# A change to a kernel

A Trainium2 kernel in raw Bass. Each change is traced through the code before it is run; then its result is given, and at the end why.

## The inputs

From the reference program:

~~~python
kernel_name = 'mk_xattn_seq_d4_seqx_r2_28bf42'
~~~

The reference program's inputs, by name, type and shape:

~~~text
x: float32 [4, 1024, 512]
ctx_2048: float32 [4, 64, 1024]
mask_S_fk1: float32 [1024]
mask_S_fk0: float32 [1024]
L0_xattn_wq: float32 [512, 512]
L0_xattn_wk: float32 [1024, 128]
L0_xattn_wv: float32 [1024, 128]
L0_xattn_wo: float32 [512, 512]
L0_xattn_norm_w: float32 [512]
L1_xattn_Wq: float32 [512, 1024]
L1_xattn_Wk: float32 [1024, 1024]
L1_xattn_Wv: float32 [1024, 1024]
L1_xattn_Wo: float32 [1024, 512]
L1_xattn_bo: float32 [512]
L1_xattn_token_indices_A: int32 [2]
L1_xattn_token_indices_B: int32 [2]
L2_xattn_wq: float32 [512, 512]
L2_xattn_wk: float32 [1024, 128]
L2_xattn_wv: float32 [1024, 128]
L2_xattn_wo: float32 [512, 512]
L2_xattn_norm_w: float32 [512]
L3_xattn_Wq: float32 [512, 1024]
L3_xattn_Wk: float32 [1024, 1024]
L3_xattn_Wv: float32 [1024, 1024]
L3_xattn_Wo: float32 [1024, 512]
L3_xattn_bo: float32 [512]
L3_xattn_token_indices_A: int32 [2]
L3_xattn_token_indices_B: int32 [2]
~~~

## The kernel

This version passes the check below. Parts that the changes do not touch are left out, as marked.

~~~python
from contextlib import ExitStack
import numpy as np
import concourse.bass as bass
from concourse import mybir
F32 = mybir.dt.float32
F32R = mybir.dt.float32r
I32 = mybir.dt.int32
ALU = mybir.AluOpType
ACT = mybir.ActivationFunctionType
AX_X = mybir.AxisListType.X
P = 128
BATCH = 4
TOKENS = 1024
D = 512
DC = D // P
KEYS = 64
CTX = 1024
CC = CTX // P
HEADS = 16
KVH = 4
HD_G = D // HEADS
HK = HEADS * KEYS
KC = HK // P
BLK = 512
NBLK = TOKENS // BLK
TT = BLK // P
HALF = 512
HH = HALF // KEYS
STEPS = 8
PAIRS = 2
ITS = PAIRS * BATCH
G_SCALE = float(np.float32(1.0) / np.sqrt(np.float32(HD_G)))
M_SCALE = 0.125
SUPPRESS = 20.0
EPS = 1e-5
AUX = TT * NBLK * KEYS + DC
def bass_cross_attention_stack(nc, xT, ctxT, wkvM, wkvG, wqG, woG, wqM, woM, normw, bo, masks, idx, xs):
    ctx = ExitStack()
    with ctx:
        def sb(name, shape, dt=F32):
            return ctx.enter_context(nc.sbuf_tensor(name, shape, dt))
        def sem(name):
            return ctx.enter_context(nc.semaphore(name))
        sFM = nc.dram_tensor("s_fm", (PAIRS, KC, DC, P, BATCH, P), F32, kind="Internal").ap()
        sFN = nc.dram_tensor("s_fn", (PAIRS, BATCH, KC, P, D), F32, kind="Internal").ap()
        sKG = nc.dram_tensor("s_kg", (PAIRS, BATCH, 2, P, KEYS), F32, kind="Internal").ap()
        sVG = nc.dram_tensor("s_vg", (PAIRS, BATCH, KEYS, P), F32, kind="Internal").ap()
        sAux = nc.dram_tensor("s_aux", (PAIRS, P, AUX), F32, kind="Internal").ap()
# ... lines 49 to 52 left out
        X = [sb(f"x{b}", [P, DC, BLK]) for b in range(NBLK)]
# ... lines 54 to 64 left out
        ring = sb("ring", [P, 4, BLK])
        spare = sb("spare", [P, BLK])
        aux = sb("aux", [P, AUX])
        ident = sb("ident", [P, P])
        small = sb("small", [P, 64])
        tiny = sb("tiny", [P, 8])
        norms = sb("norms", [P, 2 * DC])
        inv = [small[:, 4:8], small[:, 8:12]]
        mhalf = small[:, 12:16]
        hmax = [small[:, 16:24], small[:, 56:64]]
        hsum = [small[:, 24:32], tiny[:, 0:8]]
        rsum = [small[:, 32:40], small[:, 40:48]]
        gscale = small[:, 49:53]
        ones = small[:, 48:49]
        bias = aux[:, 0:TT * NBLK * KEYS].rearrange("p (t k) -> p t k", k=KEYS)
        bout = aux[:, TT * NBLK * KEYS:AUX]
        def bank(name):
            return ctx.enter_context(nc.psum_tensor(name, [P, 512], F32))
        OB = [bank(f"OB{c}") for c in range(4)]
        TB = bank("TB")
        MX = bank("MX")
        SB = [bank(f"SB{i}") for i in range(2)]
        FB = [OB[2], OB[3], TB, MX]
        names = ("ctx_in cx_hi cx_lo w_hi w_lo made taken g_hi kv_hi f_hi f_lo folded ev_a ev_d "
                 "ld_w ws_scaled ws_hi ws_lo c_in c_norm "
                 "c_made c_f c_eq c_m1 c_m2 c_m3 c_both c_sel c_scale bias_a bias_b aux_st zero idented ld_vg "
                 "ld_kg ld_x0 ld_x1 ld_aux stored0 stored1 scores copied biased maxed evac "
                 "exped hsummed summed normed trans prodd pt_hi pt_lo mixed ot_hi ot_lo outd xnew xb_hi xb_lo_p xb_lo_d "
                 "qchunk qd q_hi q_lo x_hi x_lo x_sq rmsd sq_added powd invd fold_hi fa_lo fb_lo").split()
        S = {n: sem("s_" + n) for n in names}
        w_in = [sem(f"s_w_in{i}") for i in range(4)]
        f_in = [sem(f"s_f_in{i}") for i in range(4)]
        f_st = [sem(f"s_f_st{i}") for i in range(2)]
        wg_in = [sem(f"s_wg_in{i}") for i in range(2)]
        g_st = [sem(f"s_g_st{i}") for i in range(PAIRS)]
        ld_ring = [sem(f"s_ld_ring{i}") for i in range(4)]
        block = ctx.enter_context(nc.Block())
        cx = prob[0][:, 0:2, :].rearrange("p a (b n) -> p (a b) n", n=BATCH * KEYS)
        w32 = [prob[1][:, s, :].rearrange("p (c m) -> p c m", c=CC) for s in range(4)]
        wG = X[0][:, :, :].rearrange("p a n -> p (a n)").rearrange("p (s c m) -> p s c m", s=2, c=CC)
        cxhl = xhl[:, :, :, :].rearrange("p s a (b n) -> p s (a b) n", n=BATCH * KEYS)
        flatN = foldN[:, :, :, :].rearrange("p s c n -> p (s c n)")
        whl = [flatN[:, i * 2048:(i + 1) * 2048].rearrange("p (s c m) -> p s c m", s=2, c=CC) for i in range(4)]
        f32 = [X[1][:, i, :] for i in range(4)]
        fhl = [pT[:, i, :, :] for i in range(2)]
        bd = [foldM[:, :, i, 0:HALF] for i in range(2)]
        stK = [xqhl[:, lp, 0, :].rearrange("p (s n) -> p s n", s=2) for lp in range(PAIRS)]
        stV = [pF[:, lp, 0:2 * P].rearrange("p (h n) -> p h n", h=2) for lp in range(PAIRS)]
        kG4 = kG[:, :, :].rearrange("p s (j n) -> p s j n", j=KVH)
        cst = sqsum[:, 0:64]
        idxi = small[:, 56:64].bitcast(I32)
        GROUP = 3
        MASKED = 2 * PAIRS * KC
        AFTER = 3
        EARLY = MASKED - STEPS
        ALL = PAIRS * GROUP + MASKED
        def g_step(lp, i):
            return i if lp == 0 else GROUP + (AFTER + i + 1) + i
        def m_step(n):
            return GROUP + n + min(max(n - AFTER, 0), GROUP)
        def staged(n, o):
            if n % 2 == 0:
                return ring[:, o, :] if n < 8 else X[0][:, o, :]
            if n < EARLY:
                return prob[0][:, 2 + o // 2, (o % 2) * BLK:(o % 2 + 1) * BLK]
            return wraw[:, o, :]
        def pair(n, part, r):
            rows = slice(64 * r, 64 * r + 64)
            return bd[n % 2][rows, part, :].rearrange("p (b h k) -> p b h k", b=BATCH, h=2)[:, :, r, :]
        def t_bank(ph, t):
            return MX if ph in (0, 3) and t % 2 else TB
        def fold_part(i, part):
            if i < 8:
                return foldM[:, part, i % 4, (i // 4) * HALF:(i // 4 + 1) * HALF]
            return foldN[:, part, i - 8, :]
        @block.sync
        def _(sp):
# ... lines 142 to 144 left out
            def w_load(n):
                if n >= 4:
                    sp.wait_ge(S["w_lo"], n - 3)
                sp.dma_start(w32[n % 4], wkvM[n]).then_inc(w_in[n % 4], 16)
            def f_load(n):
                if n >= 4:
                    sp.wait_ge(S["f_lo"], n - 3)
                src = (wqM if n // KC % 2 == 0 else woM)[n // (2 * KC), n % KC]
                sp.dma_start(f32[n % 4], src).then_inc(f_in[n % 4], 16)
            def f_store(n):
                lp, t = n // (2 * KC), n % KC
                for o in range(4):
                    if o < 2:
                        sp.wait_ge(S["ev_a"], 2 * n + o + 1)
                    else:
                        sp.wait_ge(S["ev_d"], 2 * n + o - 1)
                    if n // KC % 2 == 0:
                        sp.dma_start(sFM[lp, t, o].rearrange("p b n -> p (b n)"), staged(n, o)).then_inc(f_st[n % 2], 16)
                    else:
                        sp.dma_start(sFN[lp, o, t], staged(n, o)).then_inc(f_st[n % 2], 16)
            def g_store(lp, i):
                sp.wait_ge(S["taken"], g_step(lp, i) + 1)
                if i == 0:
                    for b in range(BATCH):
                        sp.dma_start(sKG[lp, b].rearrange("s p k -> p s k"),
                                     stK[lp][:, :, b * KEYS:(b + 1) * KEYS].bitcast(F32)).then_inc(g_st[lp], 16)
                else:
                    sp.dma_start(sVG[lp, 2 * (i - 1):2 * i].rearrange("b k n -> (b k) n"),
                                 stV[lp][:, i - 1]).then_inc(g_st[lp], 16)
            def kg_load(it):
                for r in range(4):
                    sp.dma_start(kG4[32 * r:32 * r + 32, :, :, KEYS * r:KEYS * (r + 1)].bitcast(F32),
                                 sKG.rearrange("l b s (j d) k -> (l b) d s j k", d=HD_G)[it]).then_inc(S["ld_kg"], 16)
            def vg_load(it):
                for a in range(2):
                    for odd in range(2):
                        col = HD_G * (2 * odd + a)
                        sp.dma_start(vG[64 * a:64 * a + 64, odd::2, col:col + HD_G],
                                     sVG.rearrange("l b k (g d) -> (l b) k g d", d=HD_G)[it]).then_inc(S["ld_vg"], 16)
# ... lines 184 to 229 left out
            sp.wait_ge(f_st[0], 16 * 64)
            sp.dma_start(X[0][:, :, :], xT[0, 0]).then_inc(S["ld_x0"], 16)
            def body(it, lp, first, last):
                b = it - BATCH * lp
                nxt = (it + 1) // BATCH
                def x_of(blk):
                    return xs[it, blk] if lp else xT[it, blk]
                def ring_load(slot, src, *waits):
                    for name, count in waits:
                        sp.wait_ge(S[name], count)
                    sp.dma_start(ring[:, slot, :], src).then_inc(ld_ring[slot], 16)
                def half(hf, c):
                    return sFM[lp, 4 * hf:4 * hf + 4, c, :, b, :].rearrange("t p n -> p t n")
                def half_load(hf, c, *waits):
                    for name, count in waits:
                        sp.wait_ge(S[name], count)
                    sp.dma_start(ring[:, c, :].rearrange("p (t n) -> p t n", t=4), half(hf, c)).then_inc(ld_ring[c], 16)
                if not first:
                    sp.wait_ge(S["scores"], 32 * it - 16)
                    kg_load(it)
                    for c in range(DC):
# ... lines 251 to 254 left out
                    for c in range(DC):
                        half_load(0, c, ("x_lo", 8 * it + c + 1), ("x_sq", 8 * it + c + 1))
                    sp.wait_ge(S["stored0"], 16 * it)
                    sp.dma_start(X[0][:, :, :], x_of(0)).then_inc(S["ld_x0"], 16)
                    for c in range(DC):
                        ring_load(c, x_of(1)[:, c, :], ("fa_lo", 4 * it + c + 1))
                else:
                    for c in range(DC):
                        half_load(0, c, ("x_lo", c + 5), ("x_sq", c + 5))
                if first:
                    sp.wait_ge(S["aux_st"], 2 * 16)
                else:
                    sp.wait_ge(S["xnew"], 16 * it)
                sp.dma_start(aux[:, :], sAux[lp]).then_inc(S["ld_aux"], 16)
                if not first:
                    sp.wait_ge(S["stored1"], 16 * it)
                sp.dma_start(X[1][:, :, :], x_of(1)).then_inc(S["ld_x1"], 16)
                for c in range(DC):
                    if first:
                        half_load(1, c, ("fa_lo", c + 1))
                    else:
                        half_load(1, c, ("x_lo", 8 * it + c + 5), ("x_sq", 8 * it + c + 5))
                if not last:
# ... lines 278 to 281 left out
            for it in range(ITS):
                body(it, it // BATCH, it == 0, it == ITS - 1)
            sp.wait_ge(S["stored0"], 16 * ITS)
            sp.wait_ge(S["stored1"], 16 * (ITS - 1 + DC))
        @block.tensor
        def _(pe):
            def three(out, a_hi, a_lo, b_hi, b_lo, start, stop):
                pe.matmul(out, a_hi, b_hi, start=start, stop=False)
                pe.matmul(out, a_hi, b_lo, start=False, stop=False)
                return pe.matmul(out, a_lo, b_hi, start=False, stop=stop)
            pe.wait_ge(S["ctx_in"], 16)
            def g_made(lp, i):
# ... lines 294 to 298 left out
                for c in range(CC):
                    if i == 0:
                        last = pe.matmul(OB[step % 2][:, 0:BATCH * KEYS], wG[:, 0, c, :], cx[:, c, :],
                                         start=(c == 0), stop=(c == CC - 1))
                    else:
                        last = pe.matmul(OB[step % 2][:, 0:P], cx[:, c, (i - 1) * P:i * P], wG[:, 1, c, :],
                                         start=(c == 0), stop=(c == CC - 1))
# ... lines 306 to 318 left out
            def folding(n):
# ... lines 320 to 324 left out
                for o in range(4):
                    cut = slice(o * P, (o + 1) * P)
                    if n > 0 and o < 2:
                        pe.wait_ge(S["ev_a"], 2 * n + o - 1)
                    elif n > 0:
                        pe.wait_ge(S["ev_d"], 2 * n + o - 3)
                    if n // KC % 2 == 0:
                        last = three(FB[o][:, :], w[:, 0, cut], w[:, 1, cut], kv[:, 0, :], kv[:, 1, :], True, True)
                    else:
                        last = three(FB[o][:, :], kv[:, 0, cut], kv[:, 1, cut], w[:, 0, :], w[:, 1, :], True, True)
                    last.then_inc(S["folded"], 1)
# ... lines 336 to 345 left out
            def q_bound(it, ph, first):
                k = 4 * it + ph
                a = 2 * it + ph
                for c in range(DC):
                    if ph == 1 and c > 0:
                        if c == DC - 1:
                            mixing(it, 1, 0, first)
                        transposes(it, 1, c - 1, first)
                    elif c == DC - 1 and not first:
                        transposes(it, 0, 0, first)
                        transposes(it, 0, 1, first)
# ... lines 357 to 359 left out
                    for j in range(4):
                        if c == 0 and first:
                            if j == 0:
                                pe.wait_ge(S["taken"], ALL if ph else ALL - STEPS)
                            elif j == 2:
                                pe.wait_ge(S["ev_a"], 2 * MASKED if ph else 2 * EARLY)
                        elif c == 0:
                            pe.wait_ge(S["xnew"], 4 * (k - 2) + j + 1)
                        last = three(OB[j][:, :], wqo[:, 0, c, j * P:(j + 1) * P], wqo[:, 1, c, j * P:(j + 1) * P],
# ... lines 369 to 374 left out
                if ph == 1:
                    pe.wait_ge(S["copied"], 16 * it + 8)
                elif not first:
                    pe.wait_ge(S["biased"], 16 * it)
                for tt in range(TT):
                    last = pe.matmul(SB[1][:, tt:tt + 1], sqsum[:, tt * P:(tt + 1) * P], ones, start=True, stop=True)
                last.then_inc(S["qchunk"], 1)
            def transposes(it, ph, t, first, tail=False):
                k = 4 * it + ph
                pr = prob[(ph - 1) % 2]
                pe.wait_ge(S["normed"], 8 * (k - 1) + 4 * (t // 4) + 4)
                if first and ph == 1 and t == 0:
                    pe.wait_ge(S["ev_d"], 2 * MASKED)
                elif ph == 3 and t == 1:
                    pe.wait_ge(S["ot_lo"], 8 * it + 8)
                elif ph == 0:
                    pe.wait_ge(S["pt_lo"], 16 * it - 8 + max(t - 1, 0))
                elif ph == 3 and t > 1:
                    pe.wait_ge(S["pt_lo"], 16 * it + t - 1)
                elif ph == 1 and t == 0:
                    pe.wait_ge(S["pt_lo"], 16 * it)
                else:
                    pe.wait_ge(S["pt_hi"], 8 * (k - 1) + t)
                out = t_bank(ph, t)
                for tt in range(TT):
                    last = pe.transpose(out[:, tt * P:(tt + 1) * P], pr[:, tt, t * P:(t + 1) * P], ident[:, :])
                last.then_inc(S["trans"], 1)
            def open_out(it, ph, c, tail=False):
                k = 4 * it + ph
                if ph < 2 and not tail:
                    pe.wait_ge(S["q_lo"], 4 * (2 * it + ph) + c + 1)
                else:
                    pe.wait_ge(S["xnew"], 4 * (k - 2) + c + 1)
            def product(it, ph, t, first, tail=False):
# ... lines 409 to 420 left out
            def mixing(it, ph, j, first):
                k = 4 * it + ph
                pe.wait_ge(S["pt_hi"], 8 * (k - 1) + 2 * j + 2)
                if j == 0:
                    pe.wait_ge(S["ld_vg"], 64 * (it + 1))
                if j > 0 or ph == 2:
                    pe.wait_ge(S["ot_lo"], 4 * (2 * it + ph - 1) + j)
                for o in range(2):
                    half = slice(64 * o, 64 * o + 64)
                    last = pe.matmul(MX[half, :], vG[:, 2 * j + o, half], pF[:, o, :], start=True, stop=True)
                last.then_inc(S["mixed"], 1)
            def out_part(it, ph, j, part):
                a = 2 * it + ph - 1
                pe.wait_ge(S["ot_lo"], 4 * a + j + 1)
                if ph == 1 and part == 0:
                    pe.wait_ge(S["ws_lo"], 8 * it + 4 + j + 1)
                for c in (2 * part, 2 * part + 1):
                    if j == 0:
                        open_out(it, ph, c)
                    last = three(OB[c][:, :], wqo[:, 0, j, c * P:(c + 1) * P], wqo[:, 1, j, c * P:(c + 1) * P],
                                 oT[:, 0, j % 2, :], oT[:, 1, j % 2, :], j == 0, j == 3)
                    if j == 3:
                        last.then_inc(S["outd"], 1)
            def scores(it, ph, u, first):
                k = 4 * it + ph
                hf, tt = u // 4, u % 4
                if u >= 2 and ph < 2:
                    pe.wait_ge(S["copied"], 16 * it + 8 * ph + u - 1)
                elif u >= 2:
                    pe.wait_ge(S["biased"], 16 * it + 8 * (ph - 2) + u - 1)
                elif u == 1 and ph < 2:
                    pe.wait_ge(S["rmsd"], 2 * it + ph + 1)
                elif ph == 0 and not first:
                    pe.wait_ge(S["biased"], 16 * it - 1)
                elif ph in (1, 2):
                    pe.wait_ge(S["copied"], 16 * it + 8 * ph - 1 + u)
                elif ph == 3:
                    pe.wait_ge(S["biased"], 16 * it + 7 + u)
                out = SB[u % 2]
                tok = slice(tt * P, (tt + 1) * P)
                if ph < 2:
                    a = 2 * it + ph
                    if u == 0:
                        pe.wait_ge(S["ld_kg"], 64 * (it + 1))
                    for i in range(2):
                        j = 2 * hf + i
                        if tt == 0:
                            pe.wait_ge(S["q_lo"], 4 * a + j + 1)
                        last = three(out[:, i * 256:(i + 1) * 256], qT[:, 0, j, tok], qT[:, 1, j, tok],
                                     kG[:, 0, j * 256:(j + 1) * 256], kG[:, 1, j * 256:(j + 1) * 256], True, True)
                else:
                    e = 2 * it + ph - 2
                    for c in range(DC):
                        if u == 0:
                            pe.wait_ge(S["xb_lo_d" if c // 2 else "xb_lo_p"], 2 * e + c % 2 + 1)
                            pe.wait_ge(S["fa_lo"], 4 * it + c + 1)
                        if u == 4:
                            pe.wait_ge(S["fb_lo"], 12 * it + c + 1)
                        last = three(out[:, :], xhl[:, 0, c, tok], xhl[:, 1, c, tok],
                                     foldM[:, 0, c, hf * HALF:(hf + 1) * HALF], foldM[:, 1, c, hf * HALF:(hf + 1) * HALF],
                                     c == 0, c == DC - 1)
                last.then_inc(S["scores"], 1)
            def grouped_first(it):
                for u in range(STEPS):
                    scores(it, 0, u, True)
                    m_made(EARLY + u)
                    if u > 0:
                        folding(EARLY + u - 1)
                folding(MASKED - 1)
            def grouped_masked(it, tail=False):
                for u in range(STEPS):
                    if u % 2 == 0 and u > 0:
                        transposes(it, 0, u, False, tail)
                        transposes(it, 0, u + 1, False, tail)
                    if u > 0:
                        product(it, 0, u - 1, False, tail)
                    if not tail:
                        scores(it, 0, u, False)
                product(it, 0, KC - 1, False, tail)
            def grouped_grouped(it, first):
                scores(it, 1, 0, first)
                for u in range(1, STEPS - 2):
                    if u % 2 == 0:
                        mixing(it, 1, u // 2, first)
                    transposes(it, 1, u + 2, first)
                    scores(it, 1, u, first)
                    out_part(it, 1, (u - 1) // 2, (u - 1) % 2)
                mixing(it, 1, 3, first)
                scores(it, 1, STEPS - 2, first)
                scores(it, 1, STEPS - 1, first)
                transposes(it, 2, 0, first)
                out_part(it, 1, 3, 0)
                out_part(it, 1, 2, 1)
                out_part(it, 1, 3, 1)
            def masked_grouped(it, first):
                transposes(it, 2, 1, first)
                scores(it, 2, 0, first)
                for u in range(1, STEPS - 1):
                    if u % 2 == 1:
                        mixing(it, 2, u // 2, first)
                    transposes(it, 2, u + 1, first)
                    if u >= 2:
                        out_part(it, 2, (u - 2) // 2, u % 2)
                    scores(it, 2, u, first)
                mixing(it, 2, 3, first)
                out_part(it, 2, 2, 1)
                scores(it, 2, STEPS - 1, first)
                transposes(it, 3, 0, first)
                out_part(it, 2, 3, 0)
                out_part(it, 2, 3, 1)
            def masked_masked(it, first):
                transposes(it, 3, 1, first)
                for s in range(1, STEPS):
                    if s % 2 == 0:
                        transposes(it, 3, s, first)
                        transposes(it, 3, s + 1, first)
                    product(it, 3, s - 1, first)
                    scores(it, 3, s - 1, first)
                product(it, 3, KC - 1, first)
                if it == ITS - 1:
                    transposes(ITS, 0, 0, False, True)
                    transposes(ITS, 0, 1, False, True)
                scores(it, 3, STEPS - 1, first)
            def body(it, first):
                q_bound(it, 0, first)
                if first:
                    grouped_first(it)
                else:
                    grouped_masked(it)
                q_bound(it, 1, first)
                grouped_grouped(it, first)
                masked_grouped(it, first)
                masked_masked(it, first)
# ... lines 554 to 558 left out
        def _(act):
            def w_hi(n):
                act.wait_ge(w_in[n % 4], 16 * (n // 4 + 1))
                if n >= 4:
                    act.wait_ge(S["made"], m_step(n - 4) + 1)
                act.activation(whl[n % 4][:, 0], w32[n % 4], ACT.Copy).then_inc(S["w_hi"], 1)
            def f_hi(n):
                act.wait_ge(f_in[n % 4], 16 * (n // 4 + 1))
                if n >= 2:
                    act.wait_ge(S["folded"], 4 * (n - 1))
                act.activation(fhl[n % 2][:, 0, :], f32[n % 4], ACT.Copy).then_inc(S["f_hi"], 1)
            def kv_hi(n):
                act.wait_ge(S["made"], m_step(n) + 1)
                if n == 0:
                    act.wait_ge(S["zero"], 3)
                if n >= 2:
                    act.wait_ge(S["folded"], 4 * (n - 1))
                for r in range(2):
                    src = OB[m_step(n) % 2][64 * r:64 * r + 64, 0:BATCH * KEYS].rearrange("p (b k) -> p b k", b=BATCH)
                    last = act.activation(pair(n, 0, r), src, ACT.Copy)
                last.then_inc(S["kv_hi"], 1)
            def taken_out(n):
                for o in range(2):
                    act.wait_ge(S["folded"], 4 * n + o + 1)
                    if n >= 2 and o == 0:
                        act.wait_ge(f_st[n % 2], 64 * (n // 2))
                    if n == EARLY + 1 and o == 0:
                        act.wait_ge(S["ws_lo"], DC)
                    act.activation(staged(n, o), FB[o][:, :], ACT.Copy).then_inc(S["ev_a"], 1)
            def x_hi(it, ph, c, first):
                a = 2 * it + ph
                act.wait_ge(ld_ring[c], 16 * (6 * it + (ph + 1 if first else 2 * ph + 1)))
                if not (first and ph == 0 and c < 2):
                    act.wait_ge(S["qchunk"], 4 * a + c - 1)
                act.activation(xqhl[:, 0, c % 2, :], ring[:, c, :], ACT.Copy).then_inc(S["x_hi"], 1)
                if c >= 2:
                    act.wait_ge(S["sq_added"], 3 * a + 1)
                elif not (first and ph == 0):
                    act.wait_ge(S["sq_added"], 3 * a - 1 + c)
                act.activation(xsq[:, c % 2, :], ring[:, c, :], ACT.Square).then_inc(S["x_sq"], 1)
            def ws_hi(it, i):
                c = i % DC
                if i < DC:
                    act.wait_ge(S["ws_scaled"], 4 * it + c + 1)
                else:
                    if c == 0:
                        act.wait_ge(S["ld_w"], 32 * (it + 1))
                    if c < DC - 1:
                        act.wait_ge(S["qchunk"], 4 * (2 * it + 1) + c + 1)
                act.activation(wqo[:, 0, c, :], wraw[:, c, :], ACT.Copy).then_inc(S["ws_hi"], 1)
            def g_hi(lp):
                step = g_step(lp, 0)
                act.wait_ge(S["made"], step + 1)
                act.activation(stK[lp][:, 0], OB[step % 2][:, 0:BATCH * KEYS], ACT.Copy).then_inc(S["g_hi"], 1)
            act.wait_ge(S["ctx_in"], 16)
            for h in range(2):
                act.activation(cxhl[:, 0, 4 * h:4 * h + 4, :], cx[:, 4 * h:4 * h + 4, :], ACT.Copy).then_inc(S["cx_hi"], 1)
            for n in range(2):
                w_hi(n)
            g_hi(0)
            for n in range(2, 4):
                w_hi(n)
            f_hi(0)
            for n in range(EARLY):
                kv_hi(n)
                if n == AFTER:
                    g_hi(1)
                w_hi(n + 4)
                if n > 0:
                    taken_out(n - 1)
                f_hi(n + 1)
                if 12 <= n < 12 + DC:
                    ws_hi(0, n - 12)
                if n == 20:
                    for i in range(PAIRS):
                        act.wait_ge(g_st[i], (BATCH + 2) * 16)
                    act.wait_ge(S["bias_b"], PAIRS)
                    x_hi(0, 0, 0, True)
                    x_hi(0, 0, 1, True)
            taken_out(EARLY - 1)
            def exp(it, ph, u):
                k = 4 * it + ph
                act.wait_ge(S["evac"], 8 * k + u + 1)
                own = prob[ph % 2][:, u % 4, (u // 4) * HALF:(u // 4 + 1) * HALF]
                if ph < 2:
                    if u == 0:
                        act.wait_ge(S["invd"], 2 * it + ph + 1)
                    act.activation(own, own, ACT.Exp, scale=inv[ph][:, u % 4:u % 4 + 1]).then_inc(S["exped"], 1)
                else:
                    act.activation(own, own, ACT.Exp).then_inc(S["exped"], 1)
            def q_hi(a):
                for j in range(4):
                    act.wait_ge(S["qd"], 4 * a + j + 1)
                    act.activation(qT[:, 0, j, :], OB[j][:, :], ACT.Copy).then_inc(S["q_hi"], 1)
            def copied(it, ph, u):
                act.wait_ge(S["scores"], 8 * (4 * it + ph) + u + 1)
                act.activation(prob[ph][:, u % 4, (u // 4) * HALF:(u // 4 + 1) * HALF], SB[u % 2][:, :],
                               ACT.Copy).then_inc(S["copied"], 1)
            def pt_hi(it, ph, t):
                act.wait_ge(S["trans"], 8 * (4 * it + ph - 1) + t + 1)
                if ph in (0, 3) and t in (3, 5, 7):
                    act.wait_ge(S["prodd"], 3 * (2 * it - (ph == 0)) + t // 2)
                to = pT[:, t % 2, 0, :] if ph in (0, 3) else pF[:, t % 2, :]
                act.activation(to, t_bank(ph, t)[:, :], ACT.Copy).then_inc(S["pt_hi"], 1)
            def ot_hi(a, j):
                act.wait_ge(S["mixed"], 4 * a + j + 1)
                act.activation(oT[:, 0, j % 2, :], MX[:, :], ACT.Copy).then_inc(S["ot_hi"], 1)
            def part_hi(it, i, first):
                act.wait_ge(ld_ring[i % 4], 16 * (6 * it + (2 if i < 4 and not first else 3 + i // 4)))
                act.activation(fold_part(i, 0), ring[:, i % 4, :], ACT.Copy).then_inc(S["fold_hi"], 1)
            def xb_hi(it, ph):
                k = 4 * it + ph
                for c in range(DC):
                    act.wait_ge(S["xnew"], 4 * (k - 1) + c + 1)
                    act.activation(xhl[:, 0, c, :], X[ph - 1][:, c, :], ACT.Copy).then_inc(S["xb_hi"], 1)
            def store(it, blk):
                act.wait_ge(S["xnew"], 16 * it + 4 * (3 + blk))
                act.dma_start(xs[it + BATCH, blk], X[blk][:, :, :]).then_inc(S[f"stored{blk}"], 16)
            def body(it, first, last):
# ... lines 678 to 689 left out
                for u in range(STEPS):
# ... lines 691 to 697 left out
                    if first and u == 0:
                        act.wait_ge(f_st[1], 64 * EARLY // 2)
                    copied(it, 0, u)
                    if u > 0:
                        exp(it, 0, u - 1)
# ... lines 703 to 708 left out
                        if u > 0:
                            taken_out(EARLY + u - 1)
                        if EARLY + u + 1 < MASKED:
                            f_hi(EARLY + u + 1)
                exp(it, 0, STEPS - 1)
                if first:
                    taken_out(MASKED - 1)
                x_hi(it, 1, 2, first)
                pt_hi(it, 1, 0)
                ws_hi(it, DC)
                x_hi(it, 1, 3, first)
                pt_hi(it, 1, 1)
                ws_hi(it, DC + 1)
                ot_hi(2 * it, 0)
                pt_hi(it, 1, 2)
                ws_hi(it, DC + 2)
                if not first:
                    store(it - 1, 1)
                q_hi(2 * it + 1)
                copied(it, 1, 0)
                ws_hi(it, DC + 3)
                for u in range(1, STEPS):
                    if u % 2 == 0:
                        ot_hi(2 * it, u // 2)
                    if u + 2 < KC:
                        pt_hi(it, 1, u + 2)
                    copied(it, 1, u)
                    if u == STEPS - 1:
                        pt_hi(it, 2, 0)
                    exp(it, 1, u - 1)
                    if first and 3 <= u < 3 + DC:
                        part_hi(it, u - 3, first)
                xb_hi(it, 1)
                pt_hi(it, 2, 1)
                exp(it, 1, STEPS - 1)
                act.wait_ge(S["scores"], 32 * it + 16)
                for s in range(1, STEPS):
                    if s % 2 == 0:
                        ot_hi(2 * it + 1, s // 2 - 1)
                    if s > 1:
                        pt_hi(it, 2, s)
                    if s <= 2:
                        part_hi(it, 2 + 2 * s, first)
                        part_hi(it, 3 + 2 * s, first)
                    elif s <= 6:
                        part_hi(it, 5 + s, first)
                    if s >= 2:
                        exp(it, 2, s - 2)
                ot_hi(2 * it + 1, 3)
                exp(it, 2, STEPS - 2)
                pt_hi(it, 3, 0)
                exp(it, 2, STEPS - 1)
                act.wait_ge(S["scores"], 32 * it + 24)
                xb_hi(it, 2)
                act.wait_ge(S["outd"], 16 * it + 8)
                pt_hi(it, 3, 1)
                for s in range(1, STEPS):
                    if s >= 2:
                        pt_hi(it, 3, s)
                    if s <= 4:
# ... lines 769 to 782 left out
            for c in range(DC):
                act.wait_ge(S["xnew"], 16 * ITS - 4 + c + 1)
                act.dma_start(xs[ITS - 1 + BATCH, 1, :, c, :], X[1][:, c, :]).then_inc(S["stored1"], 16)
        @block.vector
        def _(dve):
            def lo_part(out, psum, hi):
                return dve.tensor_tensor(out, psum, hi.bitcast(F32), ALU.subtract)
# ... lines 790 to 798 left out
            def w_lo(n):
                dve.wait_ge(S["w_hi"], n + 1)
                lo_part(whl[n % 4][:, 1], w32[n % 4], whl[n % 4][:, 0]).then_inc(S["w_lo"], 1)
            def f_lo(n):
                dve.wait_ge(S["f_hi"], n + 1)
                lo_part(fhl[n % 2][:, 1, :], f32[n % 4], fhl[n % 2][:, 0, :]).then_inc(S["f_lo"], 1)
            def g_out(lp, i):
                bank = OB[g_step(lp, i) % 2]
                if i == 0:
                    dve.wait_ge(S["g_hi"], lp + 1)
                    lo_part(stK[lp][:, 1], bank[:, 0:BATCH * KEYS], stK[lp][:, 0]).then_inc(S["taken"], 1)
                else:
                    dve.wait_ge(S["made"], g_step(lp, i) + 1)
                    dve.tensor_copy(stV[lp][:, i - 1], bank[:, 0:P]).then_inc(S["taken"], 1)
            def kv_lo(n):
                dve.wait_ge(S["kv_hi"], n + 1)
                for r in range(2):
                    src = OB[m_step(n) % 2][64 * r:64 * r + 64, 0:BATCH * KEYS].rearrange("p (b k) -> p b k", b=BATCH)
                    last = lo_part(pair(n, 1, r), src, pair(n, 0, r))
                last.then_inc(S["taken"], 1)
            def taken_out(n):
                for o in range(2, 4):
                    dve.wait_ge(S["folded"], 4 * n + o + 1)
                    if n >= 2 and o == 2:
                        dve.wait_ge(f_st[n % 2], 64 * (n // 2))
                    if n == EARLY + 1 and o == 2:
                        dve.wait_ge(S["ws_lo"], DC)
                    dve.tensor_copy(staged(n, o), FB[o][:, :]).then_inc(S["ev_d"], 1)
# ... lines 827 to 844 left out
                f_lo(n + 1)
            taken_out(EARLY - 1)
            def pt_lo(it, ph, t):
                dve.wait_ge(S["pt_hi"], 8 * (4 * it + ph - 1) + t + 1)
                lo_part(pT[:, t % 2, 1, :], t_bank(ph, t)[:, :], pT[:, t % 2, 0, :]).then_inc(S["pt_lo"], 1)
            def ot_lo(a, j):
                dve.wait_ge(S["ot_hi"], 4 * a + j + 1)
                lo_part(oT[:, 1, j % 2, :], MX[:, :], oT[:, 0, j % 2, :]).then_inc(S["ot_lo"], 1)
            def part_lo(it, i):
                dve.wait_ge(S["fold_hi"], 16 * it + i + 1)
                lo_part(fold_part(i, 1), ring[:, i % 4, :], fold_part(i, 0)).then_inc(S["fa_lo"], 1)
            def q_lo(it, ph):
                a = 2 * it + ph
                for j in range(4):
                    if j == 3:
                        dve.wait_ge(S["qchunk"], 4 * a + 4)
                        dve.tensor_scalar(inv[ph], SB[1][:, 0:TT], 1.0 / D, EPS, ALU.mult, ALU.add
                                          ).then_inc(S["rmsd"], 1)
                    dve.wait_ge(S["q_hi"], 4 * a + j + 1)
                    lo_part(qT[:, 1, j, :], OB[j][:, :], qT[:, 0, j, :]).then_inc(S["q_lo"], 1)
            def evac(it, ph, u, first):
                k = 4 * it + ph
                own = prob[ph % 2][:, u % 4, (u // 4) * HALF:(u // 4 + 1) * HALF].rearrange("p (h k) -> p h k", k=KEYS)
                bank = SB[u % 2][:, :].rearrange("p (h k) -> p h k", k=KEYS)
                if ph < 2:
                    dve.wait_ge(S["copied"], 16 * it + 8 * ph + u + 1)
                    if not (first and ph == 0 and u < 2):
                        dve.wait_ge(S["evac"], 8 * k + u - 1)
                    dve.reduce_max(hmax[u % 2], own, AX_X).then_inc(S["maxed"], 1)
                    return
                dve.wait_ge(S["scores"], 8 * k + u + 1)
                if ph == 2 and u == 0:
                    dve.wait_ge(S["ld_aux"], 16 * (it + 1))
                row = bias[:, (ph - 2) * TT + u % 4, :].unsqueeze(1).broadcast_to([P, HH, KEYS])
                dve.scalar_tensor_tensor(out=own, in0=bank, scalar=M_SCALE, in1=row, op0=ALU.mult, op1=ALU.add
                                         ).then_inc(S["biased"], 1)
                dve.wait_ge(S["biased"], 16 * it + 8 * (ph - 2) + u + 1)
                dve.wait_ge(S["evac"], 8 * k + u - 1)
                dve.reduce_max(hmax[u % 2], own, AX_X).then_inc(S["maxed"], 1)
                dve.wait_ge(S["maxed"], 8 * k + u + 1)
                dve.tensor_tensor(own, own, hmax[u % 2].unsqueeze(2).broadcast_to([P, HH, KEYS]), ALU.subtract
                                  ).then_inc(S["evac"], 1)
            def sums(it, ph, u, first):
                k = 4 * it + ph
                dve.wait_ge(S["exped"], 8 * k + u + 1)
                own = prob[ph % 2][:, u % 4, (u // 4) * HALF:(u // 4 + 1) * HALF].rearrange("p (h k) -> p h k", k=KEYS)
                if not (first and ph == 0 and u < 2):
                    dve.wait_ge(S["summed"], 8 * k + u - 1)
                dve.reduce_sum(hsum[u % 2], own, AX_X).then_inc(S["hsummed"], 1)
                dve.wait_ge(S["hsummed"], 8 * k + u + 1)
                if not (first and ph == 0 and u < 2):
                    dve.wait_ge(S["normed"], 8 * k + u - 1)
                dve.reciprocal(rsum[u % 2], hsum[u % 2]).then_inc(S["summed"], 1)
            def xnew(it, ph):
                k = 4 * it + ph
                blk = (ph - 1) % 2
                for c in range(DC):
                    dve.wait_ge(S["outd"], 4 * (k - 1) + c + 1)
                    if ph in (1, 2):
                        if c == 0:
                            dve.wait_ge(S[f"ld_x{blk}"], 16 * (it + 1))
                        dve.tensor_tensor(X[blk][:, c, :], OB[c][:, :], X[blk][:, c, :], ALU.add).then_inc(S["xnew"], 1)
                    else:
                        dve.scalar_tensor_tensor(out=X[blk][:, c, :], in0=OB[c][:, :], scalar=bout[:, c:c + 1],
                                                 in1=X[blk][:, c, :], op0=ALU.add, op1=ALU.add).then_inc(S["xnew"], 1)
            def xb_lo(it, ph):
                for c in (2, 3):
                    dve.wait_ge(S["xb_hi"], 4 * (2 * it + ph - 1) + c + 1)
                    lo_part(xhl[:, 1, c, :], X[ph - 1][:, c, :], xhl[:, 0, c, :]).then_inc(S["xb_lo_d"], 1)
            def body(it, first):
                if not first:
                    pt_lo(it, 0, 0)
                    pt_lo(it, 0, 1)
                q_lo(it, 0)
                for u in range(STEPS):
                    if not first and u >= 2:
                        pt_lo(it, 0, u)
                    if not first and u == STEPS - 1:
                        xnew(it, 0)
                    evac(it, 0, u, first)
                    if u > 0:
                        sums(it, 0, u - 1, first)
                    if not first and u < 4:
                        part_lo(it, u)
                    if first:
                        kv_lo(EARLY + u)
                        if EARLY + u + 4 < MASKED:
                            w_lo(EARLY + u + 4)
                        if u > 0:
                            taken_out(EARLY + u - 1)
                        if EARLY + u + 1 < MASKED:
                            f_lo(EARLY + u + 1)
                if first:
                    taken_out(MASKED - 1)
                sums(it, 0, STEPS - 1, first)
                ot_lo(2 * it, 0)
                q_lo(it, 1)
                evac(it, 1, 0, first)
                for u in range(1, STEPS):
                    if u % 2 == 0:
                        ot_lo(2 * it, u // 2)
                    evac(it, 1, u, first)
                    if u < STEPS - 1:
                        sums(it, 1, u - 1, first)
                    if first and 3 <= u < 3 + DC:
                        part_lo(it, u - 3)
                xnew(it, 1)
                xb_lo(it, 1)
                sums(it, 1, STEPS - 2, first)
                evac(it, 2, 0, first)
                ot_lo(2 * it + 1, 0)
                sums(it, 1, STEPS - 1, first)
                for s in range(2, STEPS):
                    if s > 2 and s % 2 == 0:
                        ot_lo(2 * it + 1, s // 2 - 1)
                    evac(it, 2, s - 1, first)
                    sums(it, 2, s - 2, first)
                ot_lo(2 * it + 1, 3)
                evac(it, 2, STEPS - 1, first)
                pt_lo(it, 3, 0)
                xnew(it, 2)
                xb_lo(it, 2)
                pt_lo(it, 3, 1)
                sums(it, 2, STEPS - 2, first)
                sums(it, 2, STEPS - 1, first)
                for s in range(1, STEPS):
                    if s >= 2:
                        pt_lo(it, 3, s)
                    evac(it, 3, s - 1, first)
                    if s >= 2:
                        sums(it, 3, s - 2, first)
                xnew(it, 3)
                if it == ITS - 1:
                    pt_lo(ITS, 0, 0)
                    pt_lo(ITS, 0, 1)
                evac(it, 3, STEPS - 1, first)
                sums(it, 3, STEPS - 2, first)
                sums(it, 3, STEPS - 1, first)
            for it in range(ITS):
                body(it, it == 0)
# ... lines 985 to 988 left out
        def _(pool):
# ... lines 990 to 996 left out
            def ws_scale(it, c, lp):
                if c == 0:
                    pool.wait_ge(S["ld_w"], 32 * it + 16)
                pool.tensor_tensor(wraw[:, c, :], wraw[:, c, :],
                                   norms[:, 4 * lp + c:4 * lp + c + 1].broadcast_to([P, D]), ALU.mult
                                   ).then_inc(S["ws_scaled"], 1)
            def ws_lo(it, i):
                c = i % DC
                pool.wait_ge(S["ws_hi"], 8 * it + i + 1)
                pool.tensor_tensor(wqo[:, 1, c, :], wraw[:, c, :], wqo[:, 0, c, :].bitcast(F32), ALU.subtract
                                   ).then_inc(S["ws_lo"], 1)
# ... lines 1008 to 1066 left out
            pool.wait_ge(S["idented"], 4)
            def less_max(it, ph, u):
                own = prob[ph % 2][:, u % 4, (u // 4) * HALF:(u // 4 + 1) * HALF].rearrange("p (h k) -> p h k", k=KEYS)
                pool.wait_ge(S["maxed"], 8 * (4 * it + ph) + u + 1)
                pool.tensor_tensor(own, own, hmax[u % 2].unsqueeze(2).broadcast_to([P, HH, KEYS]), ALU.subtract
                                   ).then_inc(S["evac"], 1)
            def norm(it, ph, u):
                own = prob[ph % 2][:, u % 4, (u // 4) * HALF:(u // 4 + 1) * HALF].rearrange("p (h k) -> p h k", k=KEYS)
                pool.wait_ge(S["summed"], 8 * (4 * it + ph) + u + 1)
                pool.tensor_tensor(own, own, rsum[u % 2].unsqueeze(2).broadcast_to([P, HH, KEYS]), ALU.mult
                                   ).then_inc(S["normed"], 1)
            def x_lo(it, ph, c, first):
# ... lines 1079 to 1087 left out
                if c == 1:
                    if not (first and ph == 0):
                        pool.wait_ge(S["qchunk"], 4 * a)
                    pool.tensor_tensor(sqsum[:, :], xsq[:, 0, :], xsq[:, 1, :], ALU.add).then_inc(S["sq_added"], 1)
                else:
                    pool.wait_ge(S["sq_added"], 3 * a + c - 1)
                    pool.tensor_tensor(sqsum[:, :], sqsum[:, :], xsq[:, c % 2, :], ALU.add).then_inc(S["sq_added"], 1)
            def part_lo(it, i):
                pool.wait_ge(S["fold_hi"], 16 * it + i + 1)
                pool.tensor_tensor(fold_part(i, 1), ring[:, i % 4, :], fold_part(i, 0).bitcast(F32), ALU.subtract
                                   ).then_inc(S["fb_lo"], 1)
            def xb_lo(it, ph):
                for c in (0, 1):
                    pool.wait_ge(S["xb_hi"], 4 * (2 * it + ph - 1) + c + 1)
                    pool.tensor_tensor(xhl[:, 1, c, :], X[ph - 1][:, c, :], xhl[:, 0, c, :].bitcast(F32),
                                       ALU.subtract).then_inc(S["xb_lo_p"], 1)
            def inverse(it, ph):
                a = 2 * it + ph
                pool.wait_ge(S["rmsd"], a + 1)
                pool.tensor_tensor(inv[ph], inv[ph], mhalf, ALU.pow).then_inc(S["powd"], 1)
                pool.wait_ge(S["powd"], a + 2)
                pool.tensor_tensor(inv[ph], inv[ph], gscale, ALU.mult).then_inc(S["invd"], 1)
            def body(it, first, nxt):
                x_lo(it, 0, 0, first)
                x_lo(it, 0, 1, first)
                if not first:
                    norm(it - 1, 3, STEPS - 3)
                x_lo(it, 0, 2, first)
                x_lo(it, 0, 3, first)
                if not first:
                    norm(it - 1, 3, STEPS - 2)
                    norm(it - 1, 3, STEPS - 1)
                inverse(it, 0)
                for u in range(STEPS):
                    if u == STEPS - 1:
                        x_lo(it, 1, 0, first)
                        x_lo(it, 1, 1, first)
                    less_max(it, 0, u)
                    if u > 0:
                        norm(it, 0, u - 1)
                x_lo(it, 1, 2, first)
                norm(it, 0, STEPS - 1)
                x_lo(it, 1, 3, first)
                for i in range(DC - 1):
                    ws_lo(it, DC + i)
                inverse(it, 1)
                for u in range(STEPS):
                    less_max(it, 1, u)
                    if 0 < u < STEPS - 1:
                        norm(it, 1, u - 1)
                    if u == 0:
                        ws_lo(it, 2 * DC - 1)
                xb_lo(it, 1)
                norm(it, 1, STEPS - 2)
                norm(it, 1, STEPS - 1)
                for u in range(STEPS - 2):
                    if u < 2:
                        part_lo(it, 4 + 2 * u)
                        part_lo(it, 5 + 2 * u)
                    else:
                        part_lo(it, 6 + u)
                        if nxt is not None:
                            ws_scale(it + 1, u - 2, nxt)
                    norm(it, 2, u)
                xb_lo(it, 2)
                norm(it, 2, STEPS - 2)
                norm(it, 2, STEPS - 1)
                for u in range(STEPS - 2):
                    if u < 4:
                        part_lo(it, 12 + u)
                    if u >= 2 and nxt is not None:
                        ws_lo(it + 1, u - 2)
                    if u < STEPS - 3:
                        norm(it, 3, u)
            for it in range(ITS):
                body(it, it == 0, None if it == ITS - 1 else (it + 1) // BATCH)
            norm(ITS - 1, 3, STEPS - 3)
            norm(ITS - 1, 3, STEPS - 2)
            norm(ITS - 1, 3, STEPS - 1)
def _chunked(w):
    return w.reshape(-1, P, w.shape[1]).transpose(1, 0, 2)
def kernel(**inputs):
# ... lines 1170 to 1192 left out
    for name, a in data.items():
        a = _np.ascontiguousarray(a)
        arrays[f"in_{name}_dram"] = a
        args.append(nc.dram_tensor(f"in_{name}_dram", a.shape, _mybir.dt.from_np(a.dtype), kind="ExternalInput").ap())
    shape = (ITS + BATCH, NBLK, P, DC, BLK)
    args.append(nc.dram_tensor("out_0_dram", shape, _mybir.dt.float32, kind="ExternalOutput").ap())
# ... lines 1199 to 1203 left out
~~~

## The check

Each version is built for the chip and then run in the instruction-level simulator with its race detector on. The run must end, and the outputs must be finite and agree with the reference within bounds. A version can fail by a data race, a semaphore race, a deadlock, NaN or inf, wrong values, a read of memory that it has not written, or a refusal by the build. The simulator fills memory that was never written with NaN and refuses most reads of bytes that still belong to an earlier tile.

## Change 1, to the kernel above

~~~diff
--- before.py
+++ after.py
@@ -88,7 +88,7 @@
         names = ("ctx_in cx_hi cx_lo w_hi w_lo made taken g_hi kv_hi f_hi f_lo folded ev_a ev_d "
                  "ld_w ws_scaled ws_hi ws_lo c_in c_norm "
                  "c_made c_f c_eq c_m1 c_m2 c_m3 c_both c_sel c_scale bias_a bias_b aux_st zero idented ld_vg "
-                 "ld_kg ld_x0 ld_x1 ld_aux stored0 stored1 scores copied biased maxed evac "
+                 "ld_kg ld_x0 ld_x1 ld_aux stored0 stored1 scores copied biased maxed evac shifted "
                  "exped hsummed summed normed trans prodd pt_hi pt_lo mixed ot_hi ot_lo outd xnew xb_hi xb_lo_p xb_lo_d "
                  "qchunk qd q_hi q_lo x_hi x_lo x_sq rmsd sq_added powd invd fold_hi fa_lo fb_lo").split()
         S = {n: sem("s_" + n) for n in names}
@@ -507,13 +507,13 @@
                     out_part(it, 1, (u - 1) // 2, (u - 1) % 2)
                 mixing(it, 1, 3, first)
                 scores(it, 1, STEPS - 2, first)
-                scores(it, 1, STEPS - 1, first)
                 transposes(it, 2, 0, first)
                 out_part(it, 1, 3, 0)
                 out_part(it, 1, 2, 1)
                 out_part(it, 1, 3, 1)
             def masked_grouped(it, first):
                 transposes(it, 2, 1, first)
+                scores(it, 1, STEPS - 1, first)
                 scores(it, 2, 0, first)
                 for u in range(1, STEPS - 1):
                     if u % 2 == 1:
@@ -637,8 +637,10 @@
                     x_hi(0, 0, 1, True)
             taken_out(EARLY - 1)
             def exp(it, ph, u):
-                k = 4 * it + ph
-                act.wait_ge(S["evac"], 8 * k + u + 1)
+                if ph < 2:
+                    act.wait_ge(S["evac"], 8 * (2 * it + ph) + u + 1)
+                else:
+                    act.wait_ge(S["shifted"], 8 * (2 * it + ph - 2) + u + 1)
                 own = prob[ph % 2][:, u % 4, (u // 4) * HALF:(u // 4 + 1) * HALF]
                 if ph < 2:
                     if u == 0:
@@ -732,13 +734,15 @@
                         ot_hi(2 * it, u // 2)
                     if u + 2 < KC:
                         pt_hi(it, 1, u + 2)
-                    copied(it, 1, u)
-                    if u == STEPS - 1:
+                    if u < STEPS - 1:
+                        copied(it, 1, u)
+                    else:
                         pt_hi(it, 2, 0)
                     exp(it, 1, u - 1)
                     if first and 3 <= u < 3 + DC:
                         part_hi(it, u - 3, first)
                 xb_hi(it, 1)
+                copied(it, 1, STEPS - 1)
                 pt_hi(it, 2, 1)
                 exp(it, 1, STEPS - 1)
                 act.wait_ge(S["scores"], 32 * it + 16)
@@ -868,8 +872,10 @@
                 bank = SB[u % 2][:, :].rearrange("p (h k) -> p h k", k=KEYS)
                 if ph < 2:
                     dve.wait_ge(S["copied"], 16 * it + 8 * ph + u + 1)
-                    if not (first and ph == 0 and u < 2):
-                        dve.wait_ge(S["evac"], 8 * k + u - 1)
+                    if ph == 0 and u < 2 and not first:
+                        dve.wait_ge(S["shifted"], 16 * it + u - 1)
+                    elif ph == 1 or u >= 2:
+                        dve.wait_ge(S["evac"], 8 * (2 * it + ph) + u - 1)
                     dve.reduce_max(hmax[u % 2], own, AX_X).then_inc(S["maxed"], 1)
                     return
                 dve.wait_ge(S["scores"], 8 * k + u + 1)
@@ -879,11 +885,14 @@
                 dve.scalar_tensor_tensor(out=own, in0=bank, scalar=M_SCALE, in1=row, op0=ALU.mult, op1=ALU.add
                                          ).then_inc(S["biased"], 1)
                 dve.wait_ge(S["biased"], 16 * it + 8 * (ph - 2) + u + 1)
-                dve.wait_ge(S["evac"], 8 * k + u - 1)
+                if ph == 2 and u < 2:
+                    dve.wait_ge(S["evac"], 16 * it + 16 + u - 1)
+                else:
+                    dve.wait_ge(S["shifted"], 8 * (2 * it + ph - 2) + u - 1)
                 dve.reduce_max(hmax[u % 2], own, AX_X).then_inc(S["maxed"], 1)
                 dve.wait_ge(S["maxed"], 8 * k + u + 1)
                 dve.tensor_tensor(own, own, hmax[u % 2].unsqueeze(2).broadcast_to([P, HH, KEYS]), ALU.subtract
-                                  ).then_inc(S["evac"], 1)
+                                  ).then_inc(S["shifted"], 1)
             def sums(it, ph, u, first):
                 k = 4 * it + ph
                 dve.wait_ge(S["exped"], 8 * k + u + 1)
@@ -940,16 +949,16 @@
                 ot_lo(2 * it, 0)
                 q_lo(it, 1)
                 evac(it, 1, 0, first)
-                for u in range(1, STEPS):
+                for u in range(1, STEPS - 1):
                     if u % 2 == 0:
                         ot_lo(2 * it, u // 2)
                     evac(it, 1, u, first)
-                    if u < STEPS - 1:
-                        sums(it, 1, u - 1, first)
+                    sums(it, 1, u - 1, first)
                     if first and 3 <= u < 3 + DC:
                         part_lo(it, u - 3)
                 xnew(it, 1)
                 xb_lo(it, 1)
+                evac(it, 1, STEPS - 1, first)
                 sums(it, 1, STEPS - 2, first)
                 evac(it, 2, 0, first)
                 ot_lo(2 * it + 1, 0)
@@ -1131,13 +1140,14 @@
                 for i in range(DC - 1):
                     ws_lo(it, DC + i)
                 inverse(it, 1)
-                for u in range(STEPS):
+                for u in range(STEPS - 1):
                     less_max(it, 1, u)
-                    if 0 < u < STEPS - 1:
+                    if u > 0:
                         norm(it, 1, u - 1)
                     if u == 0:
                         ws_lo(it, 2 * DC - 1)
                 xb_lo(it, 1)
+                less_max(it, 1, STEPS - 1)
                 norm(it, 1, STEPS - 2)
                 norm(it, 1, STEPS - 1)
                 for u in range(STEPS - 2):
~~~

### Trace

1. Hunks in order.
 - Names: one new semaphore `shifted`.
 - PE: `scores(it, 1, 7)` moves from before `transposes(it, 2, 0)` to after `transposes(it, 2, 1)`. It writes SB[1] and increments `scores`.
 - ACT `exp`: phases 0/1 wait on `evac` at 8*(2it+ph)+u+1, phases 2/3 on `shifted` at 8*(2it+ph-2)+u+1.
 - ACT body: `copied(it, 1, 7)` moves after `xb_hi(it, 1)`. It touches SB[1] and prob[1].
 - DVE `evac`: new waits on `evac`/`shifted` before hmax is rewritten; the DVE subtract now increments `shifted`.
 - DVE body: `evac(it, 1, 7)` moves after `xb_lo(it, 1)`.
 - Pool body: `less_max(it, 1, 7)` moves after `xb_lo(it, 1)`.

2. Counts of the split pair. Pool `less_max` runs for phases 0 and 1 only, 8 steps each, so `evac` rises by 16 per iteration. DVE's subtract runs for phases 2 and 3 only, so `shifted` also rises by 16. For it=0, `exp(0,0,0)` needs evac 1, `exp(0,1,7)` needs 16, `exp(0,2,0)` needs shifted 1, `exp(0,3,7)` needs 16. For it=3, `exp(3,1,0)` needs evac 8*7+1 = 57; earlier iterations give 48 and phase 0 gives 8, so the 57th is `less_max(3,1,0)`. At it=7, `exp(7,3,7)` needs 8*15+8 = 128, the total. Each semaphore has one incrementing engine, so no wait can be met by another engine's increment.

3. Do the hmax waits name the right reader? hmax[u%2] was last read two steps earlier.
 - ph 0, u 0/1, it=1: shifted 15 and 16, which are steps (0,3,6) and (0,3,7), parity 0 and 1.
 - ph 0, it=0, u<2: neither branch waits and no earlier step reads that hmax half. At u=2 the wait is evac 1, `less_max(0,0,0)`.
 - ph 1, u=0: evac 16it+7, step (0,6). ph 1, u=7: evac 16it+14, step (1,5), parity 1.
 - ph 2, u=0/1: evac 16it+15 and 16it+16, steps (1,6) and (1,7).
 - ph 2, u=2: shifted 16it+1, step (2,0). ph 3, u=0: shifted 16it+7, step (2,6).
 Every case points at the last reader of the same hmax half.

4. Does SB[1] stay protected? `scores(it,1,7)` waits `copied` at 16it+8+6 = 16it+14, which is `copied(1,5)`, the last reader of SB[1]. `scores(it,2,0)` waits 16it+8*2-1+0 = 16it+15, `copied(1,6)`, the last reader of SB[0]. `scores(it,2,1)` waits 16it+16, the moved `copied(1,7)`. The `scores` increments keep their sequence: (1,6), (1,7), (2,0). So `copied(1,7)` waiting 8(4it+1)+8 still means (1,7), and DVE's `8 * k + u + 1` in phase 2 still means (2,0).

5. PE now runs `transposes(it,2,0)` directly after `scores(it,1,6)`. It waits normed 8(4it+1)+4, so norms (1,0..3), and pt_hi 8(4it+1), so TB was drained by `pt_hi(1,7)`. It reads prob[1] columns 0..127, which lie in the first half (u 0..3). `transposes(it,2,1)` waits pt_hi one higher, `pt_hi(2,0)`, and reads columns 128..255, again first half. Could `copied(1,7)`, which writes `prob[1][:, 3, 512:1024]`, collide with those reads? The column ranges are disjoint. `transposes(2,4)` on waits normed 8(4it+1)+8, norm (1,7). The second half of prob[1] was last read for the previous iteration by `transposes(it,0,4..7)`, earlier in PE order than `scores(it,1,7)`.

6. Deadlock, walked from the end of the phase 1 loop.
 - PE: mixing(1,3) needs `pt_hi(1,7)` (ACT u=5) and ot_lo(1,2); scores(1,6) needs `copied(1,4)`; transposes(2,0) needs norm(1,3), which Pool gives at u=4; `out_part(1,3,*)` needs ot_lo j=3, given by DVE at u=6, still inside `range(1, STEPS - 1)`.
 - ACT u=6: ot_hi 3, copied(1,6), exp(1,5). u=7: pt_hi(2,0) needs trans(2,0); exp(1,6) needs less_max(1,6), still in Pool's loop of 7.
 - DVE: evac(1,6), sums(1,5), then `xnew(it,1)` needs outd; PE reaches all four `outd` without scores(1,7).
 - ACT xb_hi(1) follows xnew; DVE and Pool xb_lo follow xb_hi.
 - PE: transposes(2,1) needs pt_hi(2,0), already issued by ACT; then scores(1,7).
 - ACT copied(1,7), DVE evac(1,7), Pool less_max(1,7), ACT pt_hi(2,1) (trans precedes scores(1,7) on PE), ACT exp(1,7).
 Nothing in this chain waits backwards.

7. Continuing: DVE `sums(1,6)` needs exp(1,6), done, and `normed` through (1,4), given in Pool's loop at u=5. `evac(2,0)` needs scores(2,0), which needs xb_lo, fa_lo and copied(1,6), all earlier. Its wait evac 16it+15 is less_max(1,6). `ot_lo(2it+1,0)` needs ACT ot_hi at s=2, behind exp(1,7), the wait `scores` 32it+16, and part_hi 4 and 5. Mixing(2,0) on PE at u=1 needs pt_hi(2,1). `scores(2,1)` later needs copied(1,7), done. Pool's norm(1,6) and norm(1,7) follow sums that DVE reaches. The loop closes without a cycle.

8. Are steps lost or doubled? DVE sums(1,u-1) ran for u=1..6, steps 0..5; the new loop gives the same, then 6 and 7 after. Pool norm(1,·): old condition gave 0..5; the new loop with u>0 gives 0..5, then 6 and 7. `part_hi` and `part_lo` on u=3..6 both survive. The ACT branch for u=7 omits only `copied` and places it once afterwards. Counts match.

9. Did anything rely on scores(1,7) preceding `outd`? It reads qT and kG. qT is next rewritten by the phase 2 fold parts, behind ACT's wait `scores` 32it+16. kG is reloaded after `scores` 32(it+1)-16 = 32it+16, exactly (1,7). `xb_hi(it,1)` writes xhl, which scores(1,7) does not read. ACT's `wait_ge(S["scores"], 32*it+16)` before the phase 2 fold parts remains after the moved copy. pF[:,0] is rewritten by pt_hi(2,0) after trans(2,0), behind mixing(1,3) on PE; the Trainium skill states that matmuls start and complete in program order.

10. Lost transitive order from splitting `evac`: `exp(it,2,u)` now follows only DVE's subtract. The prob[0] bytes it reads were written by DVE after scores(2,u), behind transposes(1,*) which had waited for Pool's norms. Pool's final hmax reads of phase 1 are awaited by DVE at (2,0) and (2,1). `wait` before `reduce_max` in phase 2 of its own `biased` write stays. The ordering is complete.

11. `shifted` is created with the other names; well over 100 of the 256 semaphores remain free, and no operand or engine changed. Partly left out: ACT body, folding, x_lo, product and others; a wait on the old `evac` numbering there cannot be seen, and the verdict does not rest on one.

12. Weighing: no printed line shows a fault. The riskiest new access is `copied(it,1,7)` reading SB[1] while scores(2,1) is next to overwrite it; it closes with `pe.wait_ge(S["copied"], 16 * it + 8 * ph - 1 + u)` = 16it+16. The forecast is a pass.

Verdict before the run: it passes the check (chance of passing: 90 in 100).

### Result

The version passed the check. It also gave the right result on a Trainium2 chip.

## Why change 1 passed

A near version failed with a semaphore race:

~~~text
SemaphoreRace: DVE (I-14530) increments semaphore 145:s_evac from 16 to 17 and is not ordered after Activation (I-11619)'s wait for it >= 16, which can be met by Pool (I-18317) (incremented it to 16) and also by this update: on hardware the wait may pass after either.
~~~

From that version to this one:

~~~diff
--- before.py
+++ after.py
@@ -89,5 +89,5 @@
                  "ld_w ws_scaled ws_hi ws_lo c_in c_norm "
                  "c_made c_f c_eq c_m1 c_m2 c_m3 c_both c_sel c_scale bias_a bias_b aux_st zero idented ld_vg "
-                 "ld_kg ld_x0 ld_x1 ld_aux stored0 stored1 scores copied biased maxed evac "
+                 "ld_kg ld_x0 ld_x1 ld_aux stored0 stored1 scores copied biased maxed evac shifted "
                  "exped hsummed summed normed trans prodd pt_hi pt_lo mixed ot_hi ot_lo outd xnew xb_hi xb_lo_p xb_lo_d "
                  "qchunk qd q_hi q_lo x_hi x_lo x_sq rmsd sq_added powd invd fold_hi fa_lo fb_lo").split()
@@ -638,6 +638,8 @@
             taken_out(EARLY - 1)
             def exp(it, ph, u):
-                k = 4 * it + ph
-                act.wait_ge(S["evac"], 8 * k + u + 1)
+                if ph < 2:
+                    act.wait_ge(S["evac"], 8 * (2 * it + ph) + u + 1)
+                else:
+                    act.wait_ge(S["shifted"], 8 * (2 * it + ph - 2) + u + 1)
                 own = prob[ph % 2][:, u % 4, (u // 4) * HALF:(u // 4 + 1) * HALF]
                 if ph < 2:
@@ -871,6 +873,8 @@
                 if ph < 2:
                     dve.wait_ge(S["copied"], 16 * it + 8 * ph + u + 1)
-                    if not (first and ph == 0 and u < 2):
-                        dve.wait_ge(S["evac"], 8 * k + u - 1)
+                    if ph == 0 and u < 2 and not first:
+                        dve.wait_ge(S["shifted"], 16 * it + u - 1)
+                    elif ph == 1 or u >= 2:
+                        dve.wait_ge(S["evac"], 8 * (2 * it + ph) + u - 1)
                     dve.reduce_max(hmax[u % 2], own, AX_X).then_inc(S["maxed"], 1)
                     return
@@ -882,9 +886,12 @@
                                          ).then_inc(S["biased"], 1)
                 dve.wait_ge(S["biased"], 16 * it + 8 * (ph - 2) + u + 1)
-                dve.wait_ge(S["evac"], 8 * k + u - 1)
+                if ph == 2 and u < 2:
+                    dve.wait_ge(S["evac"], 16 * it + 16 + u - 1)
+                else:
+                    dve.wait_ge(S["shifted"], 8 * (2 * it + ph - 2) + u - 1)
                 dve.reduce_max(hmax[u % 2], own, AX_X).then_inc(S["maxed"], 1)
                 dve.wait_ge(S["maxed"], 8 * k + u + 1)
                 dve.tensor_tensor(own, own, hmax[u % 2].unsqueeze(2).broadcast_to([P, HH, KEYS]), ALU.subtract
-                                  ).then_inc(S["evac"], 1)
+                                  ).then_inc(S["shifted"], 1)
             def sums(it, ph, u, first):
                 k = 4 * it + ph
~~~

The fragile place is the handover from phase 1 to phase 2. With `less_max(it, 1, STEPS - 1)` moved behind Pool's `xb_lo(it, 1)`, nothing printed puts that Pool increment before DVE's subtract of step (2,0). `scores(it, 2, 0)` needs only `xb_lo_p`, `xb_lo_d`, `fa_lo` and `copied` 16it+15, and DVE's own old wait was `evac` 8k+u-1, which is 15 at it=0.

The near version kept one semaphore for both engines. `exp(0, 1, 7)` waited for `evac` >= 16, meant for Pool's `less_max(0, 1, 7)`. DVE's increment for (2,0) could equally supply the sixteenth count. The message names that shape: Pool took it to 16, DVE to 17, Activation waits for 16. The mapping of ids to these calls is likely, by the counts.

In the kernel before the change, `less_max(1,7)` stood before Pool's `xb_lo(it, 1)`. `xb_lo_p` gated `scores(it, 2, 0)`, and so DVE's increment.

Here DVE does `.then_inc(S["shifted"], 1)`, Pool alone increments `evac`, and every wait is renumbered at 16 per iteration. The deciding rule, that a wait must not be satisfiable by an unordered increment of another engine in place of one that it counts, comes from the message.

The trace in hindsight. The forecast was right. Step 2 decided it: "Each semaphore has one incrementing engine, so no wait can be met by another engine's increment", with 57 and 128 recounted correctly. Step 3's hmax table also recounts correctly.

Step 11's "well over 100 of the 256 semaphores remain free" is unsupported: 77 names plus 18 others make 95, but the message numbers `s_evac`, the 46th name, 145, so numbering likely starts at 100 and leaves about 61 above. The build accepted it either way.

Step 12 named the SB[1] reuse as riskiest; the near run shows that the shared `evac` count was. The pass settles, for the checker, step 11's doubt about left-out waits on `evac`.

To carry over. When a step's increment is moved later on one engine and another engine increments the same semaphore for the next phase, check that the second increment is still ordered after the first, or after every wait that counts the first. If it is ordered after neither and the wait can also be met by it in place of the first, the wait races; giving each engine its own semaphore, with every wait recounted, is one cure.
